# A change to a kernel

A Trainium2 kernel in raw Bass. Each change is traced through the code before it is run; then its result is given, and at the end why.

## The inputs

The reference program's inputs, by name, type and shape:

~~~text
L0_attn_x: float32 [2, 1024, 256]
L0_attn_W_kv_down: float32 [256, 64]
L0_attn_W_k_nope: float32 [64, 512]
L0_attn_W_k_rope: float32 [64, 256]
L0_attn_W_v: float32 [64, 512]
L0_attn_W_q_down: float32 [256, 192]
L0_attn_W_q_nope: float32 [192, 2048]
L0_attn_W_q_rope: float32 [192, 1024]
L0_attn_W_o: float32 [2048, 256]
L0_ffn_w1: float32 [1024, 256]
L0_ffn_b1: float32 [1024]
L0_ffn_w2: float32 [256, 1024]
L0_ffn_b2: float32 [256]
~~~

## The kernel

This version passes the check below. Parts that the changes do not touch are left out, as marked.

~~~python
from contextlib import ExitStack
import concourse.bass as bass
from concourse import mybir
P = 128
B, T, D = 2, 1024, 256
H, HKV = 16, 4
ROPE, NOPE, VD = 64, 128, 128
LAT, QR = 64, 192
INNER = 1024
LN_EPS, Q_EPS, QMAX = 1e-5, 1e-8, 127.0
SCALE = float(ROPE + NOPE) ** -0.5
MAGIC = 12582912.0
# ... lines 13 to 15 left out
NT = T // P
TT = N // P
RES = 4
# ... lines 19 to 21 left out
FFN_BANKS = (0, 2, 5)
HALVES = (1, 0)
QUARTERS = tuple(2 * h + k for h in HALVES for k in range(2))
REP = H // HKV
STEPS = B * REP
CH = 512
VC = LAT + 1
F32, F32R, F16, BF16, U32 = (mybir.dt.float32, mybir.dt.float32r, mybir.dt.float16, mybir.dt.bfloat16,
                             mybir.dt.uint32)
ALU, ACT, AX = mybir.AluOpType, mybir.ActivationFunctionType, mybir.AxisListType
def score_chunks():
    chunks = []
    for j in range(NT):
        q, left = j * P, T - j * P
        while left:
            w = left if left <= CH else (CH if left - CH >= 2 * P else left - 2 * P)
# ... lines 38 to 49 stand in the diff
NU = len(MAX_UNITS)
USES = NU + 1
MAX_SLOT = {0: (1, 2), 1: (1, 3), 2: (1, 4), 3: (1, 5), 5: (1, 6), 6: (2, 0), 7: (2, 1)}
assert [u for _, u in sorted((m * -NT + slot, u) for slot, (m, u) in MAX_SLOT.items())] == list(range(USES))
QHI_SLOT = 4
MISC = [
    [(2, "turn", 0), (3, "turn", 1), (5, "query", 0), (6, "query", 1)],
    [(0, "out", 0), (1, "out", 1), (2, "out", 2), (3, "out", 3), (5, "query", 0), (6, "query", 1)],
# ... lines 58 to 70 stand in the diff
TURNS = [sum(kind == "turn" for m, kind, _ in MISC_AT if m < n) for n in range(LAST + 1)]
def misc_index(n, kind, k):
    return MISC_BASE + MISC_AT[n, kind, k]
def build(nc, x, w_kv_down, w_k_nope, w_k_rope, w_v, w_q_down, w_q_nope, w_q_rope, w_o, w1, b1, w2, b2,
          cos_rows, sin_rows, out):
    with ExitStack() as ctx:
        def sb(name, shape, dt, where=ctx):
            return where.enter_context(nc.sbuf_tensor(name, shape, dt))
        def sem(name):
            return ctx.enter_context(nc.semaphore(name))
# ... lines 81 to 86 left out
        k_hi = [sb(f"k_hi{b}", [P, T], F32R) for b in range(B)]
        k_lo = [sb(f"k_lo{b}", [P, T], F32R) for b in range(B)]
# ... lines 89 to 91 left out
        cos_sb = sb("cos_sb", [P, T], F32)
        sin_sb = sb("sin_sb", [P, T], F32)
        cmask = sb("cmask", [P, T], BF16)
        ident = sb("ident", [P, P], BF16)
        identf = sb("identf", [P, P], F32)
        ones_b = sb("ones_b", [P, 2 * P + 8], BF16)
# ... lines 98 to 104 left out
        sm = {}
# ... lines 106 to 112 left out
        bnst = sb("bnst", [P, 4, 6], F32)
        m_cast = sb("m_cast", [NT, 2, P], BF16)
        m_row = [sb(f"m_row{i}", [P, T], BF16) for i in range(2)]
# ... lines 116 to 121 stand in the diff
        wv_sb = sb("wv_sb", [LAT, HKV * VD], F32, prep)
        wd = sb("wd", [P, 2, QR + LAT], F32, prep)
        wd_hi = sb("wd_hi", [P, 2, QR + LAT], F32R, prep)
        wd_lo = sb("wd_lo", [P, 2, QR + LAT], F32R, prep)
        xt_hi = [sb(f"xt_hi{i}", [P, 2, CH], F32R, prep) for i in range(2)]
        xt_lo = [sb(f"xt_lo{i}", [P, 2, CH], F32R, prep) for i in range(2)]
        wqn_a = [sb(f"wqn_a{i}", [P, REP * NOPE], F32, prep) for i in range(2)]
# ... lines 129 to 144 stand in the diff
        w2q = ffn_t[:, N:2 * N].rearrange("p (t d) -> p t d", d=INNER)
        prep.close()
        att = ExitStack()
        ctx.enter_context(att)
        wq = [sb(f"wq{i}", [P, 4, P], F32R, att) for i in range(REP)]
        q_raw = [sb(f"q_raw{i}", [P, T], F32, att) for i in range(2)]
# ... lines 151 to 163 stand in the diff
        s2_row = sb("s2_row", [P, 2, D], F32, ffn)
        hq = sb("hq", [P, INNER // P, CH], BF16, ffn)
        hq2 = sb("hq2", [P, INNER // P, CH], BF16, ffn)
        b2_row = sb("b2_row", [P, 2, D], F32, ffn)
        dg = sb("dg", [P, 2, P], F32, ffn)
        res = [sb(f"res{i}", [P, 2, D], F32, ffn) for i in range(RES)]
        hqs = [hq, hq2]
        names = """wd_in wk_in wkr_in wqr_in tab_in wo_in w12_in b1_in acc_in b2_in
# ... lines 172 to 178 stand in the diff
            att_pool att_sp f_quant_dve
            f_psum f_gelu f_max f_hrow f_hall f_step f_att f_bias f_round f_quant f_out f_mul f_res f_s2 f_dg f_dgps""".split()
        S = {n: sem(n) for n in names}
        wqn_in = [sem(f"wqn_in{i}") for i in range(2)]
        wq_stored = [sem(f"wq_stored{i}") for i in range(2)]
        kr_stored = [sem(f"kr_stored{i}") for i in range(2)]
        wq_in = [sem(f"wq_in{i}") for i in range(REP)]
        kr_in = [sem(f"kr_in{b}") for b in range(B)]
        x_parts = [sem(f"x_part{i}") for i in range(4)]
        stored = [sem(f"stored{i}") for i in range(RES)]
# ... lines 189 to 191 left out
        NPART = 4
# ... lines 193 to 199 left out
        def _(sp):
# ... lines 201 to 238 left out
            sp.wait_ge(S["down_psum"], 2 * NPART)
            sp.wait_ge(S["wkr_split"], 3)
            sp.wait_ge(S["wqk_psum"], HKV)
# ... lines 242 to 247 left out
            def store_keys(n):
                gp, t = n // 4, n % 4
                b, cb = t // 2, slice(t % 2 * CH, (t % 2 + 1) * CH)
                sp.wait_ge(S["kr_hi"], n + 1)
# ... lines 252 to 268 stand in the diff
                sp.wait_ge(S["m_cast_done"], n + 1)
                for k in range(2):
                    sp.dma_start(m_row[s % 2][k:k + 1, :], m_cast[:, k, :]).then_inc(S["m_row_in"], 16)
            row_of_maxima(0, 0)
            for g in range(HKV):
                for s in range(STEPS):
# ... lines 275 to 282 stand in the diff
                    r = s - 1
                    if 0 <= r < REP:
                        sp.wait_ge(S["misc_full"], misc_index(n, "query", 1) + 1)
                        load_wq(r, (g + 1) * REP + r)
                    if s % REP == REP - 1:
                        b = s // REP
                        sp.wait_ge(S["score_done"], NC * (n + 1))
                        for k, dst in enumerate((k_hi[b], k_lo[b])):
                            sp.dma_start(dst[0:ROPE, :].bitcast(F32), kr_dram[b, g + 1, :, k, :]).then_inc(kr_in[b], 16)
            sp.wait_ge(S["m_row_in"], 32 * LAST)
            for r in range(REP):
                sp.wait_ge(wq_in[r], 16 * HKV)
            for b in range(B):
                sp.wait_ge(kr_in[b], 32 * HKV)
# ... lines 297 to 307 left out
        def _(pool):
# ... lines 309 to 338 left out
            def keys_low(n):
                pool.wait_ge(S["kr_hi"], n + 1)
                pool.tensor_tensor(k_split[n % 2][:, 1, :], kt_a[n % 2][:, :], k_split[n % 2][:, 0, :], ALU.subtract)\
                    .then_inc(S["kr_lo"], 1)
                pool.wait_ge(S["kr_lo"], n + 1)
            for n in range(2):
                pool.wait_ge(S["kr_ab"], 2 * n + 2)
                pool.tensor_tensor(kt_a[n][:, :], kt_a[n][:, :], kt_b[:, :], ALU.add).then_inc(S["kr_sum"], 1)
                keys_low(n)
            HR = ROPE // 2
            def rotate(n, s, used):
                raw = q_raw[s % 2]
                pool.wait_ge(S["misc_used"], used)
                pool.tensor_tensor(q_swap[0:HR, :], raw[HR:ROPE, :], sin_sb[HR:ROPE, :], ALU.mult)\
                    .then_inc(S["pool_step"], 1)
                pool.wait_ge(S["pool_step"], 4 * n - 3)
                pool.tensor_tensor(q_swap[HR:ROPE, :], raw[0:HR, :], sin_sb[0:HR, :], ALU.mult)\
                    .then_inc(S["pool_step"], 1)
                pool.wait_ge(S["pool_step"], 4 * n - 2)
                pool.tensor_tensor(raw[0:ROPE, :], raw[0:ROPE, :], cos_sb[0:ROPE, :], ALU.mult)\
                    .then_inc(S["pool_step"], 1)
                pool.wait_ge(S["pool_step"], 4 * n - 1)
                pool.tensor_tensor(raw[0:ROPE, :], raw[0:ROPE, :], q_swap[:, :], ALU.add).then_inc(S["pool_step"], 1)
                pool.wait_ge(S["pool_step"], 4 * n)
# ... lines 363 to 384 stand in the diff
                    pool.wait_ge(S["score_done"], NC * (n + 1))
                    query_low(n + 2, n + 2)
            pool.wait_ge(S["qlo_done"], LAST)
            pool.sem_inc(S["att_pool"], 1)
            pool.wait_ge(S["b2_in"], 32)
            for t in range(TT // 2):
# ... lines 391 to 393 left out
                pool.tensor_tensor(a, a, b2_row[:, :, :], ALU.add).then_inc(S["f_bias"], 1)
# ... lines 395 to 401 left out
        def _(act):
# ... lines 403 to 416 left out
            def down(t):
                b, c, cb = t // 2, slice(t * CH, (t + 1) * CH), slice(t % 2 * CH, (t % 2 + 1) * CH)
# ... lines 419 to 451 left out
            for t in range(NPART):
# ... lines 453 to 455 left out
                if t == 0:
                    act.wait_ge(S["wkr_split"], 1)
                    act.activation(wkr_hi[LAT:P, :, :], wkr[LAT:P, 0:2, :], ACT.Copy).then_inc(S["wkr_split"], 1)
                if t + 2 < NPART:
                    xt(t + 2)
            def keys_high(n):
                if n >= 2:
                    act.wait_ge(kr_stored[n % 2], 16 * (n // 2))
                act.wait_ge(S["kr_sum"], n + 1)
                act.activation(k_split[n % 2][:, 0, :], kt_a[n % 2][:, :], ACT.Copy).then_inc(S["kr_hi"], 1)
            def query(n, s, idx, k):
                act.wait_ge(S["misc_full"], idx + 1)
                if k == 0 and n is not None:
                    act.wait_ge(S["qlo_done"], n - 1)
# ... lines 470 to 476 stand in the diff
            def turned_integers(kind, k, idx):
                act.wait_ge(S["misc_full"], idx + 1)
                if kind == "x":
                    ins = act.activation(qx_t[:, k % 2, k // 2 * CH:(k // 2 + 1) * CH], misc[:, :], ACT.Copy, bias=-MAGIC)
# ... lines 481 to 485 left out
                ins.then_inc(S["misc_used"], 1)
            def weight_integers(k, w, q, name, tiles):
                act.wait_ge(S["w_scaled"], 1)
# ... lines 489 to 492 left out
                act.wait_ge(S["w_rounded"], k + 1)
                act.activation(q, w, ACT.Copy, bias=-MAGIC).then_inc(S[name], 1)
# ... lines 495 to 497 left out
            for k in range(2):
                act.wait_ge(S["kvt_psum"], k + 1)
                act.activation(kv_tok[:, 8 * k:8 * k + 8, 0:LAT], bank[5 + k].rearrange("p (t l) -> p t l", l=LAT),
                               ACT.Copy).then_inc(S["kvt_hi"], 1)
            both_chunks(1)
            query_high(0, 0)
            for k in range(4):
                act.wait_ge(S["wvo_psum"], k + 1)
# ... lines 506 to 520 stand in the diff
            for s in ("prep_pe", "prep_dve", "prep_pool", "prep_sp"):
                act.wait_ge(S[s], 1)
            def turn_high(pair, k, idx):
                act.wait_ge(S["misc_full"], idx + 1)
                act.activation(o_hi[pair][:, k * CH:(k + 1) * CH], misc[:, :], ACT.Copy).then_inc(S["o_hi_done"], 1)
            for g in range(HKV):
                for s in range(STEPS):
                    n = STEPS * g + s
                    for j in range(NT):
                        for c in range(ENDS[j - 1] if j else 0, ENDS[j]):
                            _, q0, w, used = CHUNKS[c]
                            src = score[c % SBANKS][:, w - used:w]
                            o = q0 + w - used - j * P
                            act.wait_ge(S["score_done"], NC * n + (c + 1))
                            if c == (ENDS[j - 1] if j else 0):
                                act.wait_ge(S["pv_done"], NT * n + (j + 1))
                            act.activation(p_hi[j % PRING][:, o:o + used], src, ACT.Exp, scale=SCALE)
                            act.activation(src, src, ACT.Exp, scale=SCALE).then_inc(S["exp_done"], 1)
                        for slot, kind, k in misc_of(n):
                            if slot != j:
                                continue
                            idx = misc_index(n, kind, k)
                            if kind == "query":
# ... lines 544 to 549 stand in the diff
                            query_high(n + 2, s + 2)
            act.activation(sm["gelu"], sm["half"][:, 0:1], ACT.Gelu)
            act.wait_ge(S["b1_in"], 16)
            for i in range(16):
# ... lines 554 to 558 left out
                first = FFN_BANKS[i % 3] * CH
                act.activation(hid[:, half, c, :], psum[:, first:first + 2 * CH], ACT.Gelu,
                               scale=sm["s1"][:, c:c + 1], bias=sm["b1"][:, c:c + 1]).then_inc(S["f_gelu"], 1)
# ... lines 562 to 574 left out
        def _(dve):
            step = [0]
            def chained(ins):
                step[0] += 1
                ins.then_inc(S["dve_step"], 1)
                dve.wait_ge(S["dve_step"], step[0])
# ... lines 581 to 611 left out
            def down_low(t):
                b, c, cb = t // 2, slice(t * CH, (t + 1) * CH), slice(t % 2 * CH, (t % 2 + 1) * CH)
                ranks, rest = bank[2 * (t % 2)], bank[2 * (t % 2) + 1]
                dve.wait_ge(S["down_hi"], 4 * t + 1)
                dve.tensor_tensor(qc_lo[:, c], ranks, qc_hi[:, c], ALU.subtract).then_inc(S["down_lo"], 1)
# ... lines 617 to 634 left out
            dve.tensor_tensor(wd_lo[:, :, :], wd[:, :, :], wd_hi[:, :, :], ALU.subtract).then_inc(S["wd_split"], 1)
            def largest(t):
                dve.wait_ge(S["xn_done"], t + 1)
                dve.tensor_reduce(sm["xmax"][:, t:t + 1], acc[:, PT * t:PT * t + PT, :].rearrange("p t d -> p (t d)"),
                                  AX.X, ALU.max, apply_absolute_value=True).then_inc(S["xpart_done"], 1)
            layernorm(1)
            xt_low(0)
            swapped_key_weights()
            statistics(2)
# ... lines 644 to 650 stand in the diff
            dve.wait_ge(S["wkr_split"], 2)
# ... lines 652 to 667 stand in the diff
                cb = slice(n % 2 * CH, (n % 2 + 1) * CH)
                dve.wait_ge(S["kr_psum"], n + 1)
                if n >= 2:
                    dve.wait_ge(S["kr_lo"], n - 1)
                dve.tensor_tensor(kt_a[n % 2][:, :], bank[KEY_BANKS[n % 2][0]], cos_sb[:, cb], ALU.mult).then_inc(S["kr_ab"], 1)
                if n >= 1:
                    dve.wait_ge(S["kr_sum"], n)
                dve.tensor_tensor(kt_b[:, :], bank[KEY_BANKS[n % 2][1]], sin_sb[:, cb], ALU.mult).then_inc(S["kr_ab"], 1)
# ... lines 676 to 702 left out
            def pmax_use(n, s, u):
                if u < NU:
                    maxima(n, s, u)
                else:
                    cast_maxima(n)
            def normalise(n2, pv, half, odd, turned):
# ... lines 709 to 713 left out
                if turned is not None:
                    dve.wait_ge(S["misc_full"], turned)
                dve.tensor_tensor(o_norm[:, 4 * half:4 * half + 4, LAT * odd:LAT * odd + LAT], hb[:, :, 0:LAT],
                                  rc.unsqueeze(2).broadcast_to([P, 4, LAT]), ALU.mult).then_inc(S["head_read"], 1)
            def turn_low(pair, k, nth):
                dve.wait_ge(S["o_hi_done"], nth)
                c = slice(k * CH, (k + 1) * CH)
                dve.tensor_tensor(o_lo[pair][:, c], misc[:, :], o_hi[pair][:, c], ALU.subtract).then_inc(S["misc_used"], 1)
            def add_out(b, k, idx):
                dve.wait_ge(S["misc_full"], idx + 1)
                dve.wait_ge(S["acc_in"], 16)
                a = acc[:, NT * b + 2 * k:NT * b + 2 * k + 2, :]
                dve.tensor_tensor(a, misc[:, :].rearrange("p (t n) -> p t n", n=D), a, ALU.add).then_inc(S["misc_used"], 1)
            dve.wait_ge(S["tab_in"], 32)
# ... lines 728 to 735 stand in the diff
            dve.tensor_tensor(q_swap[0:HR, :], raw[HR:ROPE, :], sin_sb[HR:ROPE, :], ALU.mult)
            chained(dve.tensor_tensor(q_swap[HR:ROPE, :], raw[0:HR, :], sin_sb[0:HR, :], ALU.mult))
            chained(dve.tensor_tensor(raw[0:ROPE, :], raw[0:ROPE, :], cos_sb[0:ROPE, :], ALU.mult))
            dve.tensor_tensor(raw[0:ROPE, :], raw[0:ROPE, :], q_swap[:, :], ALU.add).then_inc(S["rotated"], 1)
            for k in range(2):
                dve.wait_ge(S["kvt_hi"], k + 1)
                dve.tensor_tensor(kv_tok[:, 8 * k:8 * k + 8, VC:VC + LAT], bank[5 + k].rearrange("p (t l) -> p t l", l=LAT),
                                  kv_tok[:, 8 * k:8 * k + 8, 0:LAT], ALU.subtract).then_inc(S["kvt_lo"], 1)
            dve.wait_ge(S["w12_in"], 32)
            dve.tensor_reduce(sm["w1s"], w1_sb, AX.X, ALU.max, apply_absolute_value=True)
# ... lines 746 to 752 left out
            dve.sem_inc(S["w_scaled"], 1)
            for k in range(4):
                dve.wait_ge(S["wvo_hi_done"], k + 1)
                dve.scalar_tensor_tensor(out=wvo_lo[:, 2 * k:2 * k + 2, :],
# ... lines 757 to 781 stand in the diff
            dve.sem_inc(S["head_read"], 2)
            dve.sem_inc(S["lo_done"], LO_BASE)
            for s in ("prep_pe", "prep_act", "prep_pool", "prep_sp"):
                dve.wait_ge(S[s], 1)
            for g in range(HKV):
                for s in range(STEPS):
                    n = STEPS * g + s
                    r = s % REP
                    for j in range(NT):
                        for c in range(ENDS[j - 1] if j else 0, ENDS[j]):
# ... lines 792 to 797 left out
                            _, q0, w, used = CHUNKS[c]
                            o = q0 + w - used - j * P
                            dve.wait_ge(S["exp_done"], NC * n + (c + 1 + SBANKS))
                            if c == (ENDS[j - 1] if j else 0):
                                dve.wait_ge(S["pv_done"], NT * n + (j + 1))
# ... lines 803 to 814 stand in the diff
            end = LAST
            normalise(2 * end + 1, NT * end + PRING, 1, 1, None)
            dve.wait_ge(S["pv_done"], NT * end + PRING)
            for k in range(2):
                dve.tensor_scalar(dg[:, k, :], identf[:, :], sm["w2s"][:, k:k + 1], None, ALU.mult).then_inc(S["f_dg"], 1)
# ... lines 820 to 866 left out
        def _(pe):
            def mm(dst, lhs, rhs, start, stop, last=None):
                ins = pe.matmul(dst, lhs, rhs, start=start, stop=stop, skip_group_check=True)
                if last is not None:
                    ins.then_inc(last, 1)
                return ins
            def split3(dst, lhs, rhs, last):
                n = len(lhs)
                for k in range(n):
                    (lh, ll), (rh, rl) = lhs[k], rhs[k]
                    mm(dst, lh, rh, k == 0, False)
                    mm(dst, lh, rl, False, False)
                    ins = mm(dst, ll, rh, False, k == n - 1)
                if last is not None:
                    ins.then_inc(last, 1)
# ... lines 882 to 891 left out
            def down(t):
                pe.wait_ge(S["xt_lo_done"], 2 * t + 2)
                for m in range(2):
                    ms = slice(m * P, (m + 1) * P)
# ... lines 896 to 929 left out
            for t in range(NPART):
# ... lines 931 to 933 left out
                if t + 2 < NPART:
                    turn_xn(t + 2)
            pe.wait_ge(S["wkr_split"], 3)
            pe.wait_ge(S["wqt_copied"], 2 * HKV)
# ... lines 938 to 948 stand in the diff
                           [(k_hi[b][LAT:P, cb], k_lo[b][LAT:P, cb])], S["kr_psum"] if k else None)
            def query(b, r, k, idx):
                pe.wait_ge(S["misc_used"], idx)
                w = wq[r]
                c = slice(b * T + k * CH, b * T + (k + 1) * CH)
                mm(misc[:, :], w[:, 0, :], qc_hi[:, c], True, False)
                mm(misc[:, :], w[:, 0, :], qc_lo[:, c], False, False)
                mm(misc[:, :], w[:, 1, :], qc_hi[:, c], False, False)
                mm(misc[:, :], w[:, 2, :], qc_rest[:, c], False, False)
# ... lines 958 to 963 stand in the diff
                    query(0, m, k, 2 * m + k)
            def max_unit(n, s, u):
                b = (s % STEPS) // REP
                pe.wait_ge(S["max_read"], USES * n + u)
                for i, o in MAX_UNITS[u]:
                    w = max((i + 1) * P, 2 * P)
                    for c in range(0, w, CH):
# ... lines 971 to 977 stand in the diff
                if u < NU:
                    max_unit(n, s, u)
                else:
# ... lines 981 to 1007 stand in the diff
                    qs = slice((i - j) * P, (i - j + 1) * P)
# ... lines 1009 to 1015 stand in the diff
                for i in range(4):
                    ins = pe.transpose(misc[:, i * P:(i + 1) * P], o_norm[:, 4 * k + i, :], identf[:, :])
                ins.then_inc(S["misc_full"], 1)
            def out_product(o, k, entry):
                for i in range(2):
                    ts_ = slice((2 * k + i) * P, (2 * k + i + 1) * P)
                    oi = o[:, i * D:(i + 1) * D]
                    for p in range(2):
                        hi, lo = wvo_hi[:, entry + p, :], wvo_lo[:, entry + p, :]
# ... lines 1025 to 1028 left out
            def out_tiles(k, entry, idx):
                pe.wait_ge(S["misc_used"], idx)
                out_product(misc, k, entry).then_inc(S["misc_full"], 1)
# ... lines 1032 to 1039 stand in the diff
            for k in range(2):
                for i in range(8):
                    t = 8 * k + i
# ... lines 1043 to 1055 left out
            def turn_integers(kind, k, idx):
                pe.wait_ge(S["misc_used"], idx)
                if kind == "x":
                    pe.wait_ge(S["x_rounded"], k // 2 + 1)
# ... lines 1060 to 1062 left out
                else:
                    pe.wait_ge(S["w1q_done" if k < 2 else "w2q_done"], 1)
                    for i in range(8):
                        tile = (w1q[:, i, k * P:(k + 1) * P] if k < 2
                                else w2q[:, i % 2, 4 * (k - 2) + i // 2::INNER // P])
# ... lines 1068 to 1085 stand in the diff
            pe.wait_ge(S["ones_set"], 5)
            for k in range(2):
                ins = mm(head[k][:, 0:4 * VC], ones_b[:, 0:P], ones_b[:, 0:4 * VC], True, True)
# ... lines 1089 to 1091 left out
            pe.sem_inc(S["pv_done"], PRING)
            for g in range(HKV):
                for s in range(STEPS):
                    n = STEPS * g + s
# ... lines 1096 to 1102 stand in the diff
                                if u == 0:
                                    pe.wait_ge(S["qhi_done"], n + m + 1)
                                    if (s + m) % REP == 0:
# ... lines 1106 to 1111 stand in the diff
                            idx = misc_index(n, kind, k)
                            if kind == "query":
                                m = s + 3
                                b, r = q_of(m)
                                if k == 0:
                                    pe.wait_ge(wq_in[r], 16 * g + (16 if m < STEPS else 32))
# ... lines 1118 to 1134 stand in the diff
            pe.wait_ge(S["lo_done"], NC * end + LO_BASE)
            pe.wait_ge(S["max_read"], USES * end)
            for i in range(16):
# ... lines 1138 to 1201 left out
~~~

## The check

Each version is built for the chip and then run in the instruction-level simulator with its race detector on. The run must end, and the outputs must be finite and agree with the reference within bounds. A version can fail by a data race, a semaphore race, a deadlock, NaN or inf, wrong values, a read of memory that it has not written, or a refusal by the build. The simulator fills memory that was never written with NaN and refuses most reads of bytes that still belong to an earlier tile.

## Change 1, to the kernel above

~~~diff
--- before.py
+++ after.py
@@ -38,12 +38,12 @@
             chunks.append((j, q - P, 2 * P, P) if w == P else (j, q, w, w))
             q, left = q + w, left - w
     return chunks
-KEY_BANKS = ((0, 1), (2, 5))
+KEY_BANKS = ((0, 1), (2, 3))
 WVO_BANKS = (0, 1, 2, 6)
 CHUNKS = score_chunks()
 NC = len(CHUNKS)
 ENDS = [max(c for c, x in enumerate(CHUNKS) if x[0] == j) + 1 for j in range(NT)]
-SBANKS, PRING = 3, 4
+SBANKS, PRING, QRING = 3, 4, 3
 LO_BASE = SBANKS
 assert NC % SBANKS == 0 and NT % PRING == 0
 MAX_UNITS = [[(7, 0)], [(6, 0)], [(5, 0)], [(4, 0)], [(3, 0), (2, CH)], [(1, 0), (0, CH)]]
@@ -58,13 +58,18 @@
     [(2, "turn", 0), (3, "turn", 1), (5, "query", 0), (6, "query", 1)],
     [(5, "query", 0), (6, "query", 1)],
 ]
-EXTRA = {0: [(j, "w", j) for j in range(4)], 1: [(j, "x", j) for j in range(4)],
-         2: [(0, "x", 4), (1, "x", 5)], 3: [(0, "x", 6), (1, "x", 7)]}
-ROUND_AT = {(0, 1): 0, (0, 3): 1, (1, 1): 2, (2, 1): 3}
+EXTRA = {0: [(0, "ka", 2), (1, "kb", 2), (2, "ka", 3), (3, "kb", 3), (4, "w", 0), (7, "w", 1)],
+         1: [(0, "w", 2), (1, "w", 3), (7, "xmax", 0)],
+         3: [(j, "x", j) for j in range(4)] + [(4, "x", 4), (7, "x", 5)], 4: [(0, "x", 6), (1, "x", 7)],
+         6: [(0, "ka", 4), (1, "kb", 4)], 7: [(0, "ka", 5), (1, "kb", 5), (2, "ka", 6), (3, "kb", 6)],
+         8: [(0, "ka", 7), (1, "kb", 7)]}
+LARGEST_AT = {(0, 4): 0, (0, 7): 1, (1, 2): 2, (1, 4): 3}
+ROUND_AT = {(2, 1): 0, (2, 3): 1, (2, 5): 2, (2, 7): 3}
 MISC_BASE = 6
 LAST = HKV * STEPS
 def misc_of(n):
-    return EXTRA.get(n, []) + [x for x in MISC[n % REP] if not (x[1] == "query" and n + 3 >= LAST) and not (x[1] != "query" and n < 2)]
+    usual = [x for x in MISC[n % REP] if not (x[1] == "query" and n + 3 >= LAST) and not (x[1] != "query" and n < 2)]
+    return sorted(EXTRA.get(n, []) + usual, key=lambda x: x[0])
 MISC_AT = {(n, kind, k): i for i, (n, kind, k) in enumerate((n, kind, k) for n in range(LAST)
                                                            for _, kind, k in misc_of(n))}
 MISC_END = MISC_BASE + len(MISC_AT)
@@ -116,6 +121,13 @@
         psum = ctx.enter_context(nc.psum_tensor("psum", [P, 8 * CH], F32))
         bank = [psum[:, i * CH:(i + 1) * CH] for i in range(8)]
         score, pmax, head, misc = bank[0:3], psum[:, 3 * CH:5 * CH], bank[5:7], bank[7]
+        keys_mem = ExitStack()
+        ctx.enter_context(keys_mem)
+        wkr_hi = sb("wkr_hi", [P, 2, HKV * ROPE], F32R, keys_mem)
+        wkr_lo = sb("wkr_lo", [P, 2, HKV * ROPE], F32R, keys_mem)
+        kt_a = [sb(f"kt_a{i}", [P, CH], F32, keys_mem) for i in range(2)]
+        kt_b = sb("kt_b", [P, CH], F32, keys_mem)
+        k_split = [sb(f"k_split{i}", [P, 2, CH], F32R, keys_mem) for i in range(2)]
         prep = ExitStack()
         ctx.enter_context(prep)
         wk_sb = sb("wk_sb", [LAT, HKV * NOPE], F32, prep)
@@ -129,16 +141,11 @@
         wqn_r = [sb(f"wqn_r{i}", [QR - P, REP * NOPE], F32, prep) for i in range(2)]
         wqn_t = sb("wqn_t", [P, REP, QR], F32, prep)
         wkr = sb("wkr", [P, 2, HKV * ROPE], F32, prep)
-        wkr_hi = sb("wkr_hi", [P, 2, HKV * ROPE], F32R, prep)
-        wkr_lo = sb("wkr_lo", [P, 2, HKV * ROPE], F32R, prep)
         wkv_t = sb("wkv_t", [P, 2 * HKV, LAT], F32, prep)
         wqr_a = sb("wqr_a", [P, H, ROPE], F32, prep)
         wqr_r = sb("wqr_r", [P, H, ROPE], F32, prep)
         w_split = [sb(f"w_split{i}", [P, REP, 4, P], F32R, prep) for i in range(2)]
         kv_f = sb("kv_f", [P, N], F32, prep)
-        kt_a = [sb(f"kt_a{i}", [P, CH], F32, prep) for i in range(2)]
-        kt_b = sb("kt_b", [P, CH], F32, prep)
-        k_split = [sb(f"k_split{i}", [P, 2, CH], F32R, prep) for i in range(2)]
         w1_sb, w2_sb = (w[:, :, :, :].bitcast(F32).rearrange("p h k m -> p (h k m)").rearrange("p (t n) -> p t n", t=t)
                         for w, t in zip(w_split, (INNER // P, D // P)))
         w1q = ffn_t[:, 0:N].rearrange("p (t d) -> p t d", d=D)
@@ -151,13 +158,14 @@
         q_swap = sb("q_swap", [ROPE, T], F32, att)
         q_lo = [sb(f"q_lo{i}", [P, T], F32R, att) for i in range(2)]
         junk = sb("junk", [P, T], BF16, att)
-        q_hi = [sb(f"q_hi{i}", [P, T], F32R, att) for i in range(4)]
+        q_hi = [sb(f"q_hi{i}", [P, T], F32R, att) for i in range(QRING)]
         p_hi = [sb(f"p_hi{i}", [P, T], F16, att) for i in range(PRING)]
         p_lo = [sb(f"p_lo{i}", [P, T], F16, att) for i in range(PRING)]
         o_norm = sb("o_norm", [P, NT, 2 * LAT], F32, att)
         o_hi = [sb(f"o_hi{i}", [P, T], F32R, att) for i in range(2)]
         o_lo = [sb(f"o_lo{i}", [P, T], F32R, att) for i in range(2)]
         att.close()
+        keys_mem.close()
         ffn = ExitStack()
         ctx.enter_context(ffn)
         hid = sb("hid", [P, 2, INNER // P, T], F32, ffn)
@@ -172,7 +180,7 @@
             consts var_done rstd_done pool_half ones_set xn_done dve_step xt_psum xt_hi_done xt_lo_done wd_split
             down_psum down_hi down_lo wkr_split wt_psum wt_copied wqt_psum wqt_copied wqk_psum wqk_hi wqk_lo
             wqr_hi wqr_lo kr_psum kr_ab kr_sum kr_hi kr_lo kv_pow kvt_psum kvt_hi kvt_lo wvo_psum wvo_hi_done
-            wvo_lo_done xpart_done xmax_done xall_done xrow_spread f_hrow_spread x_rounded w_scaled w_rounded w1q_done w2q_done
+            wvo_lo_done xpart_done xmax_done f_hrow_spread x_rounded w_scaled w_rounded w1q_done w2q_done
             prep_pe prep_act prep_dve prep_pool prep_sp
             score_done exp_done lo_done pv_done head_read max_done max_read misc_full misc_used
             rotated pool_step qhi_done qlo_done o_hi_done m_split m_cast_done m_row_in norm_step
@@ -252,17 +260,14 @@
                 sp.wait_ge(S["kr_lo"], n + 1)
                 sp.dma_start(kr_dram[b, 2 * gp:2 * gp + 2, :, :, cb].rearrange("g r k t -> (g r) k t"),
                              k_split[n % 2][:, :, :].bitcast(F32)).then_inc(kr_stored[n % 2], 16)
-            for b in range(B):
-                for n in range(2 * b, 2 * b + 2):
-                    store_keys(n)
+            def first_keys(b):
                 for i in range(2):
                     sp.wait_ge(kr_stored[i], 16 * (b + 1))
                 sp.dma_start(k_hi[b][0:ROPE, :].bitcast(F32), kr_dram[b, 0, :, 0, :]).then_inc(kr_in[b], 16)
                 sp.dma_start(k_lo[b][0:ROPE, :].bitcast(F32), kr_dram[b, 0, :, 1, :]).then_inc(kr_in[b], 16)
-            for n in range(4, 8):
+            for n in range(2):
                 store_keys(n)
-            for i in range(2):
-                sp.wait_ge(kr_stored[i], 16 * 4)
+            first_keys(0)
             sp.sem_inc(S["prep_sp"], 1)
             sp.wait_ge(S["ones_set"], 5)
             def row_of_maxima(n, s):
@@ -275,8 +280,16 @@
                     n = STEPS * g + s
                     if n + 1 < LAST:
                         row_of_maxima(n + 1, s + 1)
-                    if n == 3:
-                        sp.wait_ge(S["misc_full"], misc_index(3, "x", 7) + 1)
+                    for _, kind, k in misc_of(n):
+                        if kind == "kb":
+                            store_keys(k)
+                    if n == 0:
+                        first_keys(1)
+                    if n == 9:
+                        for i in range(2):
+                            sp.wait_ge(kr_stored[i], 16 * 4)
+                    if n == 4:
+                        sp.wait_ge(S["misc_full"], misc_index(4, "x", 7) + 1)
                         sp.dma_start(acc[:, :, :], x_tok).then_inc(S["acc_in"], 16)
                     if g + 1 == HKV:
                         continue
@@ -363,22 +376,21 @@
                 pool.sem_inc(S["rotated"], 1)
             def query_low(n, s):
                 pool.wait_ge(S["qhi_done"], n + 1)
-                pool.tensor_tensor(q_lo[s % 2][:, :], q_raw[s % 2][:, :], q_hi[s % 4][:, :], ALU.subtract)\
+                pool.tensor_tensor(q_lo[s % 2][:, :], q_raw[s % 2][:, :], q_hi[n % QRING][:, :], ALU.subtract)\
                     .then_inc(S["qlo_done"], 1)
                 pool.wait_ge(S["qlo_done"], n + 1)
             pool.wait_ge(S["rotated"], 1)
             rotate(1, 1, 4)
             query_low(0, 0)
-            keys_low(2)
-            keys_low(3)
-            keys_low(4)
             query_low(1, 1)
-            keys_low(5)
-            rotate(2, 2, 6)
             pool.sem_inc(S["prep_pool"], 1)
             for s in ("prep_pe", "prep_act", "prep_dve", "prep_sp"):
                 pool.wait_ge(S[s], 1)
+            rotate(2, 2, 6)
             for n in range(LAST):
+                for _, kind, k in misc_of(n):
+                    if kind == "kb":
+                        keys_low(k)
                 if n + 3 < LAST:
                     rotate(n + 3, n + 3, misc_index(n, "query", 1) + 1)
                 if n + 2 < LAST:
@@ -470,7 +482,7 @@
                 act.activation(q_raw[s % 2][:, k * CH:(k + 1) * CH], misc[:, :], ACT.Copy).then_inc(S["misc_used"], 1)
             def query_high(n, s):
                 act.wait_ge(S["rotated"], n + 1)
-                act.activation(q_hi[s % 4][:, :], q_raw[s % 2][:, :], ACT.Copy).then_inc(S["qhi_done"], 1)
+                act.activation(q_hi[n % QRING][:, :], q_raw[s % 2][:, :], ACT.Copy).then_inc(S["qhi_done"], 1)
             def both_chunks(m):
                 for k in range(2):
                     query(m if m == 2 else None, m, 2 * m + k, k)
@@ -506,15 +518,9 @@
                 act.activation(wvo_hi[:, 2 * k:2 * k + 2, :], bank[WVO_BANKS[k]].rearrange("p (h n) -> p h n", n=D),
                                ACT.Copy, scale=sm["kpow"]).then_inc(S["wvo_hi_done"], 1)
             weight_integers(0, w1_sb, w1q, "w1q_done", INNER // P)
-            keys_high(2)
             query_high(1, 1)
-            keys_high(3)
-            keys_high(4)
             query(2, 2, 4, 0)
-            keys_high(5)
             query(2, 2, 5, 1)
-            keys_high(6)
-            keys_high(7)
             weight_integers(1, w2_sb, w2q, "w2q_done", D // P)
             act.sem_inc(S["prep_act"], 1)
             act.sem_inc(S["exp_done"], SBANKS)
@@ -544,6 +550,8 @@
                                 query(n + 3, s + 3, idx, k)
                             elif kind in ("w", "x"):
                                 turned_integers(kind, k, idx)
+                            elif kind == "kb":
+                                keys_high(k)
                             elif kind == "turn":
                                 turn_high(1 if s % REP == 0 else 0, k, idx)
                         if j == QHI_SLOT and n + 2 < LAST:
@@ -644,7 +652,6 @@
             xt_low(1)
             layernorm(2)
             statistics(3)
-            largest(0)
             down_low(0)
             layernorm(3)
             weight_low(0)
@@ -652,16 +659,11 @@
             dve.tensor_tensor(wkr_lo[LAT:P, :, :], wkr[LAT:P, 0:2, :], wkr_hi[LAT:P, :, :], ALU.subtract)\
                .then_inc(S["wkr_split"], 1)
             xt_low(2)
-            largest(1)
             down_low(1)
             weight_low(1)
             xt_low(3)
-            largest(2)
             down_low(2)
             weight_low(2)
-            largest(3)
-            dve.wait_ge(S["xpart_done"], NPART)
-            dve.tensor_reduce(sm["xrow"], sm["xmax"], AX.X, ALU.max).then_inc(S["xmax_done"], 1)
             down_low(3)
             weight_low(3)
             def keys_products(n):
@@ -728,8 +730,6 @@
             latent_powers()
             keys_products(0)
             keys_products(1)
-            dve.wait_ge(S["xrow_spread"], 1)
-            dve.tensor_reduce(sm["xall"], bank[3][:, 0:P], AX.X, ALU.max).then_inc(S["xall_done"], 1)
             HR = ROPE // 2
             dve.wait_ge(S["misc_used"], 2)
             raw = q_raw[0]
@@ -757,25 +757,30 @@
                                          in0=bank[WVO_BANKS[k]].rearrange("p (h n) -> p h n", n=D),
                                          scalar=sm["kpow"], in1=wvo_hi[:, 2 * k:2 * k + 2, :],
                                          op0=ALU.mult, op1=ALU.subtract).then_inc(S["wvo_lo_done"], 1)
-            dve.wait_ge(S["xall_done"], 1)
-            chained(dve.tensor_scalar(sm["sx"], sm["xall"], 1.0 / QMAX, Q_EPS, ALU.mult, ALU.max))
-            dve.tensor_scalar(sm["s1"], sm["w1s"], sm["sx"], None, ALU.mult)
-            chained(dve.reciprocal(sm["rsx"], sm["sx"]))
+            def activation_scale(idx):
+                dve.wait_ge(S["misc_full"], idx + 1)
+                dve.tensor_reduce(sm["xall"], misc[:, 0:P], AX.X, ALU.max).then_inc(S["misc_used"], 1)
+                dve.wait_ge(S["misc_used"], idx + 1)
+                chained(dve.tensor_scalar(sm["sx"], sm["xall"], 1.0 / QMAX, Q_EPS, ALU.mult, ALU.max))
+                dve.tensor_scalar(sm["s1"], sm["w1s"], sm["sx"], None, ALU.mult)
+                chained(dve.reciprocal(sm["rsx"], sm["sx"]))
+            def rotated_half(kind, n, idx):
+                cb = slice(n % 2 * CH, (n % 2 + 1) * CH)
+                dve.wait_ge(S["misc_full"], idx + 1)
+                if kind == "ka":
+                    dve.wait_ge(S["kr_lo"], n - 1)
+                    dve.tensor_tensor(kt_a[n % 2][:, :], misc[:, :], cos_sb[:, cb], ALU.mult).then_inc(S["misc_used"], 1)
+                else:
+                    dve.wait_ge(S["kr_sum"], n)
+                    dve.tensor_tensor(kt_b[:, :], misc[:, :], sin_sb[:, cb], ALU.mult).then_inc(S["misc_used"], 1)
+                    dve.wait_ge(S["misc_used"], idx + 1)
+                    dve.tensor_tensor(kt_a[n % 2][:, :], kt_a[n % 2][:, :], kt_b[:, :], ALU.add).then_inc(S["kr_sum"], 1)
             def round_part(t):
                 part = acc[:, PT * t:PT * (t + 1), :].rearrange("p t d -> p (t d)")
                 dve.wait_ge(S["xt_psum"], 2 * NPART)
                 dve.tensor_scalar(part, part, sm["rsx"], MAGIC, ALU.mult, ALU.add).then_inc(S["x_rounded"], 1)
-            for n in range(2, 9):
-                if n < 8:
-                    keys_products(n)
-                    dve.wait_ge(S["kr_ab"], 2 * n + 2)
-                    dve.tensor_tensor(kt_a[n % 2][:, :], kt_a[n % 2][:, :], kt_b[:, :], ALU.add).then_inc(S["kr_sum"], 1)
-                pmax_use(0, 0, n - 2)
-                if n > 6:
-                    m = n - 1
-                    dve.wait_ge(S["kr_hi"], m + 1)
-                    dve.tensor_tensor(k_split[m % 2][:, 1, :], kt_a[m % 2][:, :], k_split[m % 2][:, 0, :], ALU.subtract)\
-                       .then_inc(S["kr_lo"], 1)
+            for u in range(USES):
+                pmax_use(0, 0, u)
             for k in range(2):
                 pmax_use(1, 1, k)
             dve.sem_inc(S["prep_dve"], 1)
@@ -803,12 +808,21 @@
                             dve.tensor_tensor(p_lo[j % PRING][:, o:o + used], score[c % SBANKS][:, w - used:w],
                                               p_hi[j % PRING][:, o:o + used], ALU.subtract).then_inc(S["lo_done"], 1)
                         for slot, kind, k in misc_of(n):
+                            if kind in ("ka", "kb") and j == slot:
+                                rotated_half(kind, k, misc_index(n, kind, k))
+                            if kind == "xmax" and j == slot:
+                                activation_scale(misc_index(n, kind, k))
                             if kind == "turn" and j == slot:
                                 turn_low(1 if r == 0 else 0, k, TURNS[n] + k + 1)
                             if kind == "out" and j == slot:
                                 add_out(1 - s // REP, k, misc_index(n, kind, k))
+                        if (n, j) in LARGEST_AT:
+                            largest(LARGEST_AT[n, j])
                         if (n, j) in ROUND_AT:
                             round_part(ROUND_AT[n, j])
+                        if (n, j) == max(LARGEST_AT):
+                            dve.wait_ge(S["xpart_done"], NPART)
+                            dve.tensor_reduce(sm["xrow"], sm["xmax"], AX.X, ALU.max).then_inc(S["xmax_done"], 1)
                         if j == 6:
                             turned = misc_index(n, "turn", 1) + 1 if r % 2 == 0 and n > 0 else None
                             normalise(2 * n + 2, NT * n + PRING + 4, 0, s % 2, turned)
@@ -938,11 +952,8 @@
             def keys(n):
                 gp, t = n // 4, n % 4
                 b, cb = t // 2, slice(t % 2 * CH, (t % 2 + 1) * CH)
-                if n < 2:
-                    pe.wait_ge(S["down_lo"], 3 * (NPART - 1 + n))
-                    pe.wait_ge(S["down_hi"], 4 * (NPART - 1 + n))
-                else:
-                    pe.wait_ge(S["kr_ab"], 2 * (n - 2) + 2)
+                pe.wait_ge(S["down_lo"], 3 * (NPART - 1 + n))
+                pe.wait_ge(S["down_hi"], 4 * (NPART - 1 + n))
                 for k in range(2):
                     ms = slice(gp * P, (gp + 1) * P)
                     split3(bank[KEY_BANKS[n % 2][k]], [(wkr_hi[LAT:P, k, ms], wkr_lo[LAT:P, k, ms])],
@@ -958,6 +969,13 @@
                 mm(misc[:, :], w[:, 3, :], qc_rest[:, c], False, True, S["misc_full"])
             def spread_rows(o, rows):
                 return pe.transpose(o[:, 0:P], rows.broadcast_to([P, P]), identf[:, :])
+            def loop_keys(kind, n, idx):
+                gp, t = n // 4, n % 4
+                b, cb = t // 2, slice(t % 2 * CH, (t % 2 + 1) * CH)
+                ms, k = slice(gp * P, (gp + 1) * P), 0 if kind == "ka" else 1
+                pe.wait_ge(S["misc_used"], idx)
+                split3(misc[:, :], [(wkr_hi[LAT:P, k, ms], wkr_lo[LAT:P, k, ms])],
+                       [(k_hi[b][LAT:P, cb], k_lo[b][LAT:P, cb])], S["misc_full"])
             def first_queries(m):
                 pe.wait_ge(wq_in[m], 16)
                 for k in range(2):
@@ -971,7 +989,7 @@
                         cw = min(CH, w - c)
                         if w - c > CH and w - c - CH < 2 * P:
                             cw = CH
-                        ins = mm(pmax[:, o + c:o + c + cw], q_hi[s % 4][:, i * P:(i + 1) * P], k_hi[b][:, c:c + cw],
+                        ins = mm(pmax[:, o + c:o + c + cw], q_hi[n % QRING][:, i * P:(i + 1) * P], k_hi[b][:, c:c + cw],
                                  True, True)
                 ins.then_inc(S["max_done"], 1)
             def pmax_use(n, s, u):
@@ -981,27 +999,26 @@
                     pe.wait_ge(S["max_read"], USES * n + NU)
                     pe.transpose(pmax[0:NT, 0:P], sm["mcol"][:, NT * (s % 2):NT * (s % 2 + 1)], identf[:, :])\
                       .then_inc(S["max_done"], 1)
-            def scores(n, s, j):
+            def scores(n, s, c):
                 b = s // REP
+                j, q0, w, used = CHUNKS[c]
                 ks = slice(j * P, (j + 1) * P)
-                for c in range(ENDS[j - 1] if j else 0, ENDS[j]):
-                    _, q0, w, used = CHUNKS[c]
-                    qs = slice(q0, q0 + w)
-                    o = score[c % SBANKS][:, 0:w]
-                    pe.wait_ge(S["lo_done"], NC * n + (c + 1))
-                    qh, ql = q_hi[s % 4], q_lo[s % 2]
-                    diagonal = q0 + w - used == j * P
-                    if diagonal:
-                        mm(o[:, w - used:w - used + P], cmask[:, T - P:T], ident[:, :], True, False)
-                    mm(o, ones_b[:, 0:P], m_row[s % 2][:, qs], not diagonal, False)
-                    mm(o, k_hi[b][:, ks], qh[:, qs], False, False)
-                    mm(o, k_lo[b][:, ks], qh[:, qs], False, False)
-                    mm(o, k_hi[b][:, ks], ql[:, qs], False, True, S["score_done"])
-            def values(s, j, lo, read=None):
+                qs = slice(q0, q0 + w)
+                o = score[c % SBANKS][:, 0:w]
+                pe.wait_ge(S["lo_done"], NC * n + (c + 1))
+                qh, ql = q_hi[n % QRING], q_lo[s % 2]
+                diagonal = q0 + w - used == j * P
+                if diagonal:
+                    mm(o[:, w - used:w - used + P], cmask[:, T - P:T], ident[:, :], True, False)
+                mm(o, ones_b[:, 0:P], m_row[s % 2][:, qs], not diagonal, False)
+                mm(o, k_hi[b][:, ks], qh[:, qs], False, False)
+                mm(o, k_lo[b][:, ks], qh[:, qs], False, False)
+                mm(o, k_hi[b][:, ks], ql[:, qs], False, True, S["score_done"])
+            def values(s, j, lo, read=None, tiles=(0, NT)):
                 b = (s % STEPS) // REP
                 pe.wait_ge(S["lo_done"], lo)
                 v = kv_tok[:, NT * b + j, :]
-                for i in range(j, NT):
+                for i in range(max(j, tiles[0]), tiles[1]):
                     if read is not None and i % 4 == 0:
                         pe.wait_ge(S["head_read"], read[i // 4])
                     o = head[i // 4][:, (i % 4) * VC:(i % 4 + 1) * VC]
@@ -1009,7 +1026,8 @@
                     mm(o, p_hi[j % PRING][:, qs], v[:, 0:VC], j == 0 and i % 4 == 0, False)
                     mm(o[:, 0:LAT], p_hi[j % PRING][:, qs], v[:, VC:VC + LAT], False, False)
                     ins = mm(o, p_lo[j % PRING][:, qs], v[:, 0:VC], False, True)
-                ins.then_inc(S["pv_done"], 1)
+                if tiles[1] == NT:
+                    ins.then_inc(S["pv_done"], 1)
             def turn_pair(k, idx, read):
                 pe.wait_ge(S["head_read"], read)
                 pe.wait_ge(S["misc_used"], idx)
@@ -1032,8 +1050,6 @@
             first_queries(0)
             keys(0)
             keys(1)
-            pe.wait_ge(S["xmax_done"], 1)
-            spread_rows(bank[3], sm["xrow"]).then_inc(S["xrow_spread"], 1)
             pe.wait_ge(S["kv_pow"], 1)
             pe.wait_ge(S["kr_ab"], 4)
             pe.wait_ge(S["wqk_lo"], 3 * HKV)
@@ -1068,18 +1084,13 @@
                         ins = pe.transpose(misc.bitcast(BF16)[:, i * P:(i + 1) * P], tile, ident[:, :])
                 ins.then_inc(S["misc_full"], 1)
             pe.wait_ge(S["wvo_lo_done"], 4)
-            pe.wait_ge(S["xall_done"], 1)
-            for n in range(2, 9):
-                if n < 8:
-                    keys(n)
-                if n == 2:
-                    pe.wait_ge(S["qhi_done"], 1)
-                    pe.wait_ge(kr_in[0], 32)
-                pmax_use(0, 0, n - 2)
-                if n in (4, 5):
+            pe.wait_ge(S["qhi_done"], 1)
+            pe.wait_ge(kr_in[0], 32)
+            for u in range(USES):
+                pmax_use(0, 0, u)
+                if u in (2, 3):
                     pe.wait_ge(wq_in[2], 16)
-                    query(0, 2, n - 4, 4 + n - 4)
-            pe.wait_ge(S["kr_ab"], 16)
+                    query(0, 2, u - 2, 4 + u - 2)
             pe.wait_ge(S["qhi_done"], 2)
             for u in range(2):
                 pmax_use(1, 1, u)
@@ -1096,7 +1107,13 @@
                     pe.wait_ge(S["qlo_done"], n + 1)
                     pe.wait_ge(S["m_row_in"], 32 * n + 32)
                     for j in range(NT):
-                        scores(n, s, j)
+                        first = ENDS[j - 1] if j else 0
+                        if j < 2:
+                            v = (s - 1 + STEPS, NT - 2 + j, NC * n + LO_BASE - (NC - ENDS[NT - 2 + j])
+                                 if j == 0 else NC * n + LO_BASE)
+                        else:
+                            v = (s, j - 2, NC * n + (LO_BASE + ENDS[j - 2]), (2 * n + 1, 2 * n + 2) if j == 2 else None)
+                        scores(n, s, first)
                         if j in MAX_SLOT:
                             m, u = MAX_SLOT[j]
                             if n + m < LAST:
@@ -1106,6 +1123,12 @@
                                         b = (s + m) % STEPS // REP
                                         pe.wait_ge(kr_in[b], 32 * g + (32 if b else 64))
                                 pmax_use(n + m, s + m, u)
+                        early = 0
+                        if ENDS[j] - first > 1:
+                            if j >= 2:
+                                early = NT // 2
+                                values(*v, tiles=(0, early))
+                            scores(n, s, first + 1)
                         for slot, kind, k in misc_of(n):
                             if slot != j:
                                 continue
@@ -1118,17 +1141,18 @@
                                 query(b, r, k, idx)
                             elif kind in ("w", "x"):
                                 turn_integers(kind, k, idx)
+                            elif kind in ("ka", "kb"):
+                                loop_keys(kind, k, idx)
+                            elif kind == "xmax":
+                                pe.wait_ge(S["misc_used"], idx)
+                                pe.wait_ge(S["xmax_done"], 1)
+                                spread_rows(misc, sm["xrow"]).then_inc(S["misc_full"], 1)
                             elif kind == "turn":
                                 turn_pair(k, idx, 2 * n + 2)
                             else:
                                 out_tiles(k, 2 * g + 2 * (s // REP) - 2, idx)
-                        if j < 2 and n == 0:
-                            pass
-                        elif j < 2:
-                            values(s - 1 + STEPS, NT - 2 + j, NC * n + LO_BASE - (NC - ENDS[NT - 2 + j])
-                                   if j == 0 else NC * n + LO_BASE)
-                        else:
-                            values(s, j - 2, NC * n + (LO_BASE + ENDS[j - 2]), (2 * n + 1, 2 * n + 2) if j == 2 else None)
+                        if j >= 2 or n > 0:
+                            values(*v, tiles=(early, NT))
             end = LAST
             values(STEPS - 1, NT - 2, NC * end + LO_BASE - 1)
             values(STEPS - 1, NT - 1, NC * end + LO_BASE)
~~~

### Trace

1. Hunks in order.
 - KEY_BANKS for odd keys: (2,5) becomes (2,3). QRING = 3.
 - EXTRA, LARGEST_AT, ROUND_AT, misc_of: key, weight, xmax and x items are rescheduled in bank 7 and sorted by slot.
 - SBUF: new `keys_mem` stack holds wkr_hi/lo, kt_a, kt_b and k_split. It opens before `prep` and closes after `att`. q_hi has 3 buffers.
 - Semaphores xall_done, xrow_spread leave.
 - SP: `first_keys`; stores 2..7 move into the loop; the acc reload moves from n=3 to n=4.
 - Pool: keys_low in the loop, rotate(2) after the barrier.
 - Act: q_hi[n % QRING]; keys_high in the loop.
 - DVE: `largest`, `activation_scale`, `rotated_half` in the loop.
 - PE: `loop_keys`, scores per chunk, values with `tiles`.

2. KEY_BANKS. keys(1) writes banks 2 and 3, which down(3) used. It waits `down_lo` 3*4=12 and `down_hi` 16, all of down. The next writer of bank 3, max_unit(0,0,0), follows `pe.wait_ge(S["kr_ab"], 4)`, after both DVE reads. No conflict.

3. q_hi ring. query_high(n+2) at slot 4 writes the slot of n-1. Act has already waited `score_done` above NC*n, so every scores(n-1) matmul is over. query_low(n-1) precedes them through `qlo_done`. For n=31, 31%3=1, consistent everywhere, since every index uses n.

4. The misc chain. n=0: ka2@0, kb2@1, ka3@2, kb3@3, w0@4, queries@5,6, w1@7, so indices 6..13. Each item takes one misc_full and one misc_used: `ka` and `kb` one each, xmax one through its reduce. kb2 waits `kr_sum` 2, supplied by pool's two prep sums. Its add waits `misc_used` idx+1, which also covers the earlier kt_a write. The next bank 7 write waits that count, so no other increment can meet it.

5. Could kt_a or k_split be reused too soon? ka6 (n=7) waits kr_lo 5, from keys_low(4) in pool's n=6. keys_high(6) waits kr_stored[0] 48, from store 4 in SP's n=6, after row_of_maxima(7), which needs only DVE slot 5 of step 6. ka7 waits kr_lo 6, from pool's n=7. No cycle. Group 2 is loaded at n=11, after the 64 counts waited at n=9. first_keys(1) at n=0 waits 32 on both, and PE at n=2, slot 6 waits kr_in[1] 32. Ordered.

6. xmax. The last `largest` is (1,4), the reduce follows xpart_done 4, and PE's spread at (1,7) waits xmax_done. rsx exists before ROUND_AT (2,1); x turns begin at n=3. The acc reload waits for x7 at n=4, and add_out begins at n=5 behind acc_in. Sound.

7. Split values. CHUNKS gives 2,2,2,2,1,1,1,1, so NC=12 and ENDS=2,4,6,8,9,10,11,12. Early parts occur at j=2 and 3: tiles 0..3, then 4..7 with the single pv_done. Early value 0 needs lo of chunks 0 and 1 only, which DVE reaches in slot 0. read[0]=2n+1 is met by step n-1. Nothing is lost or blocked.

8. SBUF aliases. keys_mem is 2+2+4+2+8 = 18 KiB. Prep and att both now start 18 KiB above base. Within prep, offsets 0..39 KiB are unchanged, and the att buffers written before the barrier (wq, q_raw, q_swap, q_lo, junk, q_hi[0..1]) end at 38, so those overlaps are as they were. Total space: att plus keys is 78+18 = 96 KiB against a former peak of 93 (ffn). The persistent tensors are partly left out, so the sum cannot be formed.

9. The end overlay is different. ffn starts at base, after `keys_mem.close()`: hid 0-64 KiB, s2_row 64-66, hq 66-74, hq2 74-82, b2_row 82-84, dg 84-85, res 85-93. The old att was 8+8+4+8+2+16+8+8+4+8+8 = 82 KiB, so b2_row, dg and res lay wholly outside it. New att offsets from base: wq 18-26, q_raw 26-34, q_swap 34-38, q_lo 38-46, junk 46-48, q_hi 48-60, p_hi 60-68, p_lo 68-76, o_norm 76-80, o_hi[0] 80-84, o_hi[1] 84-88, o_lo 88-96. So b2_row lies on the upper half of o_hi[0], and dg on the first KiB of o_hi[1].

10. Does anything order dg against o_hi[1]? DVE, after the loop, runs `normalise(2 * end + 1, ...)`, waits `pv_done`, then writes `dg[:, k, :]`. Heads of steps 30 and 31 are normalised only by then, and their turn would be at n=32, so it must come after the loop. By `turn_high(1 if s % REP == 0 else 0, ...)` the pair for such a turn is 1: `o_hi[pair][:, k * CH:(k + 1) * CH]` with k=0 is 84-86 KiB, all of dg. That act write waits `misc_full`; turn_pair waits `head_read`, which the last normalise raises. Neither count comes from the later dg writes. DVE can still be writing dg while the turn proceeds.

11. Could a left-out line order them? The tail of PE, act and DVE is not printed. The old layout needed no such wait, since dg shared no byte with att. Even with dg first, the turn would overwrite it before or while PE reads it, unless that read came earlier.

12. b2_row similarly: its DMA is in unseen lines, and o_hi[0], turned at n=30, must stay alive until the last output product. pool waits only `b2_in` before its first bias lines as printed. hq2 (74-82) now also covers o_norm and half of o_hi[0], where it formerly covered o_lo. The printed waits close neither.

13. Weighing. The schedule, counts and rings hold. The 18 KiB shift puts dg and b2_row, written at the tail as independent buffers, over live o_hi. The Trainium skill's "The Big Picture" page says engines run in parallel and order only through semaphores, and none printed joins the DVE dg write to act's last turn. A data race is forecast first.

Verdict before the run: it fails with a data race (chance of passing: 14 in 100).

### Result

The version failed with a data race.

~~~text
RaceCondition: Single-core race (core 0)
WRITE(o_hi1) without proper synchronization with prior op WRITE(dg) which is DVE instruction #1484, but this WRITE is only synchronized with DVE instructions through #1483.
Prior Instruction I-5345 : DVE TensorScalarPtr wait:S[pv_done]>=260 out=[dt.float32@dg_set:[[256, 128], [1, 128]]] in=[dt.float32@identf_set:[[128, 128], [1, 128]], dt.float32@small_set+92:[[256, 128], [1, 1]]] op0=AluOpType.mult reverse0=False op1=AluOpType.bypass reverse1=False apply_transpose=False is_tensor_scalar_addr=False is_scalar_tensor_tensor=False is_tensor_tensor_scan=False negate_second_output=False  update:S[f_dg]++1
Current Instruction I-2732 : ACT Activation wait:S[misc_full]>=148 out=[dt.float32r@o_hi1_set:[[1024, 128], [1, 512]]] in=[dt.float32@psum_set+3584:[[4096, 128], [1, 512]], 0, 1, 0] func=ActivationFunctionType.Copy  update:S[o_hi_done]++1
~~~

## Trying a fix

Steps 9 and 10 found this fault: `WRITE(dg)` is DVE #1484, I-5345, and `WRITE(o_hi1)` is Act's I-2732, ordered only through DVE #1483. The repair must seat `dg` and its neighbours `b2_row` and `res` on bytes already dead, the finished `keys_mem` range.

~~~diff
--- before.py
+++ after.py
@@ -169,11 +169,11 @@
         ffn = ExitStack()
         ctx.enter_context(ffn)
+        b2_row = sb("b2_row", [P, 2, D], F32, ffn)
+        dg = sb("dg", [P, 2, P], F32, ffn)
+        res = [sb(f"res{i}", [P, 2, D], F32, ffn) for i in range(RES)]
         hid = sb("hid", [P, 2, INNER // P, T], F32, ffn)
         s2_row = sb("s2_row", [P, 2, D], F32, ffn)
         hq = sb("hq", [P, INNER // P, CH], BF16, ffn)
         hq2 = sb("hq2", [P, INNER // P, CH], BF16, ffn)
-        b2_row = sb("b2_row", [P, 2, D], F32, ffn)
-        dg = sb("dg", [P, 2, P], F32, ffn)
-        res = [sb(f"res{i}", [P, 2, D], F32, ffn) for i in range(RES)]
         hqs = [hq, hq2]
         names = """wd_in wk_in wkr_in wqr_in tab_in wo_in w12_in b1_in acc_in b2_in
~~~

The three buffers take 0-11 KiB, inside the 18 KiB of `keys_mem`, whose last use precedes the tail. `hid` moves to 11-75, over buffers whose last PE reads precede its matmuls; `hq` and `hq2` cover 77-93, over `o_norm`, `o_hi` and `o_lo`. The total stays 93 KiB. The risk is a left-out tail wait that is too weak for the new overlaps, but the old layout likely needed equally strong waits. Chance of passing: 86 in 100.

The patched version passed the check.

With these seats `dg` shares no byte with `o_hi`, and the check finds no race and right values; the patch was not run on a chip. "The repair must seat" is too strong: moving the `dg` write behind all that the last read of `o_hi[1]` needs from DVE, with a wait for that read, would order that pair too. The patch cures the fault and keeps all of the change. It gives up the low seat of `hid`: `hid`, `s2_row`, `hq` and `hq2` each shift up 11 KiB. "The total stays 93 KiB" holds for `ffn`; `att` with `keys_mem` still reaches 96. The forecast guessed at left-out tail waits. Moving `b2_row` or `res` was not tested alone.

## Why change 1 failed

Two engines that write the same bytes need a semaphore between the writes; the message reports these two writes without proper synchronization, and the overlap comes from the code. In the earlier kernel `att` ended at 82 KiB, below `dg`, so disjoint bytes protected the pair.

Of DVE's last instructions, the final turn needs only the last `normalise`, through `head_read` and then `misc_full`, and the `dg` write follows that `normalise`. The call of this turn is in left-out lines, but the message bears it out: the order on DVE ends at #1483, one before the `dg` write.

A chip would be harmed (not run): the Trainium skill's "The Big Picture" says engines run in parallel and that unsynced access to the same memory is a real hazard. Whichever of the two writes lands second destroys the other's value, unless that value has already been read.

The trace in hindsight. The forecast was right, by the reported cause. Steps 9 and 10 decided it and hold: the offsets, and a turn that waits only for the last `normalise`. Steps 11 and 12 rest partly on the left-out tail. The first result settles the doubt about an unseen wait for `dg`. It does not settle step 12's `b2_row` over `o_hi[0]`, since the run stopped at `dg`. Step 9 left out that `res`, at 85 to 93 KiB, also lay over the rest of `o_hi[1]` and part of `o_lo`. The patched version has no such overlap: there `b2_row` takes 0 to 2 KiB, the bytes of `wkr_hi`. Its `hq` and `hq2`, at 77 to 93 KiB, still lie over `o_norm`, `o_hi` and `o_lo`, and the check passed.

To carry over. When a change lengthens the life of buffers under a region that is later reused, recompute both layouts byte by byte, and for each new overlap find the wait between the old region's last access and the new buffer's first write.
